# A change to a kernel

A Trainium2 kernel in raw Bass. Each change is traced through the code before it is run; then its result is given, and at the end why.

## The inputs

The reference program's inputs, by name, type and shape:

~~~text
x: float32 [3125, 64]
src: int32 [100000]
dst: int32 [100000]
edge_attr_16: float32 [100000, 16]
edge_attr_32: float32 [100000, 32]
edge_type_3: int32 [100000]
node_type_2: int32 [3125]
L0_gnn_W1: float32 [2, 64, 64]
L0_gnn_b1: float32 [2, 64]
L0_gnn_W2: float32 [2, 64, 64]
L0_gnn_b2: float32 [2, 64]
L0_gnn_W3: float32 [2, 64, 64]
L0_gnn_b3: float32 [2, 64]
L0_gnn_W4: float32 [2, 64, 64]
L0_gnn_b4: float32 [2, 64]
L0_gnn_W5: float32 [3, 16, 64]
L0_gnn_b5: float32 [3, 64]
L1_gnn_We: float32 [32, 64]
L1_gnn_be: float32 [64]
L1_gnn_Wm: float32 [64, 64]
L1_gnn_bm: float32 [64]
~~~

## The kernel

This version passes the check below. Parts that the changes do not touch are left out, as marked.

~~~python
import concourse.bass as bass
from concourse import mybir
from contextlib import ExitStack
N_NODES = 3125
N_EDGES = 100000
C = 64
F0, F1 = 16, 32
T_EDGE = 3
P = 128
NP = 125
NT = N_NODES // NP
CH = 512
TILES = CH // P
CHUNKS = 2 * -(-N_EDGES // (4 * CH))
HALF = CHUNKS * CH
EP = 2 * HALF
ROW = 256
ROWS = EP // ROW
PER_P = EP // P
CUT_ROW = 2 * (HALF - 1)
DUMP = EP
EPS = 1e-7
LN_EPS = 1e-5
GROUPS = 5
BOUNDS = (0, 6, 12, 18, 23, 25)
BATCH = 4
NT_DVE = 8
RING = 8
AHEAD = 8
ZEROS = 28
ZEROS_EARLY = 7
ZEROS_NEXT = 11
FIRST = 6
WHOLE = NP // 16 * 16
BIG = 1e30
EACH = CHUNKS // 2
PAIRS = EACH
SPLIT = 2
KT = (NT + SPLIT - 1) // SPLIT
KHALF = (KT + 1) // 2
PE_J = TILES - 1
PE_EDGES = 2 * P
PAIR_EDGES = 2 * PE_EDGES
RING1 = 4
SLOTS = 4
FEATS1 = 4
ROUND = float(2 ** 23)
MIDDLE = N_NODES // 2
PICK_LEAD = 5
PICK_RING = 6
PICKED = sorted([*range(0, CHUNKS, 2), *range(11, CHUNKS - 2, 6)])
PICKS = len(PICKED)
UNITS = -(-PICKS // 2)
PIECES = [(u * NT + a, u * NT + b) for u in range(PICK_LEAD) for a, b in ((0, KT), (KT, NT))]
AHEAD_PIECES = len(PIECES)
while PIECES[-1][1] < UNITS * NT:
    PIECES.append((PIECES[-1][1], min(UNITS * NT, PICK_LEAD * NT + round(7.3 * (len(PIECES) - AHEAD_PIECES + 1)))))
def gnn_program(nc, t, out):
    f32, bf16, f16, i32 = mybir.dt.float32, mybir.dt.bfloat16, mybir.dt.float16, mybir.dt.int32
    ALU, ACT, AX = mybir.AluOpType, mybir.ActivationFunctionType, mybir.AxisListType
    ctx = ExitStack()
    with ctx:
        def sb(name, shape, dt=f32):
            return ctx.enter_context(nc.sbuf_tensor(name, shape, dt))
        def pb(name, cols):
            return ctx.enter_context(nc.psum_tensor(name, [P, cols], f32))
        def sem(name):
            return ctx.enter_context(nc.semaphore(name))
        def sems(name):
            return [sem(f"{name}_{s}") for s in range(2)]
        def scratch(name, shape, dt=f32):
            return nc.dram_tensor(name, shape, dt).ap()
# ... lines 73 to 78 left out
        d_h24 = scratch("d_h24", [N_NODES, 2 * C])
# ... lines 80 to 95 left out
        w_nodes = sb("w_nodes", [C + 1, 2, 4 * C])
# ... lines 97 to 104 left out
        x_typed = [b[0:C + 1, :, :, :].rearrange("p a i c -> p (a i c)")[:, 0:N_NODES]
                   for b in typed]
        x_sb = sb("x_sb", [NP, NT, C])
        H_all = sb("H", [P, NT, 4 * C])
        H = H_all[0:NP, :, :]
# ... lines 110 to 174 left out
        before, y, down, mexp = h3d, q2_sb, msg, run
        up = [w[:, :, :, :].rearrange("p j h c -> p (j h c)") for w in prob_wide]
        taken = [0]
        def carve(cols):
            taken[0] += cols
            return block1[:, taken[0] - cols:taken[0]]
# ... lines 181 to 192 left out
        slots, parts = ([zeros[:, :].bitcast(f16)[:, b * PAIR_EDGES:(b + 1) * PAIR_EDGES] for b in at]
                        for at in (range(SLOTS), range(SLOTS, SLOTS + 2)))
        hot = [b[0:NP, :].bitcast(bf16).rearrange("p (k e) -> p k e", k=KT) for b in (late_all, edge_lists)]
        table = [ntype_all[:, :].bitcast(bf16)[:, q * 2 * KT * C:(q + 1) * 2 * KT * C].rearrange("p (i c) -> p i c", c=C)
                 for q in range(3)]
        hot0 = hot
# ... lines 199 to 203 left out
        def by_table(ap):
            return ap.rearrange("p i (w c) -> p i w c", w=2)
# ... lines 206 to 214 left out
        squares = (sq, across)
        cut0 = sb("cut0", [NP, C])
        mean = sb("mean", [NP, NT])
        var = sb("var", [NP, NT])
        std = sb("std", [NP, NT])
        rstd = sb("rstd", [NP, NT])
        got1 = H[:, :, 0:2 * C].rearrange("p i (q c) -> p i q c", q=2)
        cut1, mx, dmx, wgt = (b[:, :].bitcast(f32)[:, 0:2 * C].rearrange("p (q c) -> p q c", q=2) for b in le)
        mm, bm_wide = (b[:, :].bitcast(f32)[:, 0:C] for b in sign)
        featsT = [[b[:, 0:BATCH * NP] for b in pair] for pair in (feat, featm)]
        cross_all = prod[1][:, 0:2 * C]
        cross_sums = cross_all[0:NP, :].rearrange("p (q c) -> p q c", q=2)
        base = typed[1][0:NP, 0, :, :]
        wide = [pb(f"wide{s}", 2 * CH) for s in range(2)]
        bank = [pb(f"bank{b}", CH) for b in range(4)]
        q_sum = [wide[0][:, s * CH:(s + 1) * CH] for s in range(2)]
        p_pick = [wide[1][:, s * CH:(s + 1) * CH] for s in range(2)]
        p_inj, p_num, p_prob, p_out0 = bank
        p_m, p_decay, p_out1 = bank[0:3], bank[3], wide[0]
        p_hot = [wide[1][:, s * CH:(s + 1) * CH] for s in range(2)]
        s_const, s_nodes, s_edges = sem("s_const"), sem("s_nodes"), sem("s_edges")
        s_w24, s_w31 = sem("s_w24"), sem("s_w31")
        s_wzero, s_weights, s_ones = sem("s_wzero"), sem("s_weights"), sem("s_ones")
        s_keys, s_iota, s_zeros = sem("s_keys"), sem("s_iota"), sem("s_zeros")
        s_half, s_signs = sem("s_half"), sem("s_signs")
        s_typed, s_proj, s_sel = sem("s_typed"), sem("s_proj"), sem("s_sel")
        s_h24, s_h3, s_rowlists, s_lists = sem("s_h24"), sem("s_h3"), sem("s_rowlists"), sem("s_lists")
        s_row_i, s_end, s_shift = sem("s_row_i"), sem("s_end"), sem("s_shift")
        s_first_i, s_last_i, s_injzero, s_inj = sem("s_first_i"), sem("s_last_i"), sem("s_injzero"), sem("s_inj")
        s_fix, s_fixed, s_mbcol, s_mbps, s_mb_i = sem("s_fix"), sem("s_fixed"), sem("s_mbcol"), sem("s_mbps"), sem("s_mb_i")
        s_vec, s_fix_row = sem("s_vec"), sem("s_fix_row")
# ... lines 246 to 271 left out
        s_feats, s_fT, s_fTsb, s_y = sem("s_feats"), sem("s_fT"), sem("s_fTsb"), sem("s_y")
        block = ctx.enter_context(nc.Block())
        def chunk_of(c):
            return (c % 2, c // 2, c) if 0 <= c < CHUNKS else None
        def nodes_at(g):
            return slice(BOUNDS[g], BOUNDS[g + 1])
        def size(g):
            return BOUNDS[g + 1] - BOUNDS[g]
        def group_of(i):
            return sum(i >= b for b in BOUNDS[1:])
        def batches(g):
            return [(g, n, a, min(a + BATCH, size(g))) for n, a in enumerate(range(0, size(g), BATCH))]
        batches_to = [sum(len(batches(k)) for k in range(g)) for g in range(GROUPS + 1)]
        def tiles_of(c):
            return PE_J if c in PICKED else TILES
        def rows_to(c):
            return sum(16 * 2 * tiles_of(k) for k in range(c % RING, c + 1, RING))
        def rows_of_stage0(b):
            return rows_to(max(range(b, CHUNKS, RING)))
        copies0 = [len(range(s, UNITS, 2)) for s in range(2)]
        slots0 = [16 * len(range(b, UNITS, SLOTS)) for b in range(SLOTS)]
        def columns_of(u):
            return min(2, PICKS - 2 * u) * PE_EDGES
        def rows_of_unit(u):
            first, last = PICKED[2 * u:2 * u + 2][0], PICKED[2 * u:2 * u + 2][-1]
            rows = d_pick[first:last + 1:max(last - first, 1), :].rearrange("(o a) e -> o a e", o=1)
            return rows.to_broadcast([P, columns_of(u) // PE_EDGES, PE_EDGES])
        def piece_of(tile):
            return next(p for p, (a, b) in enumerate(PIECES) if a <= tile < b)
        def first_piece(u):
            return piece_of(u * NT)
        def last_piece(u):
            return piece_of(u * NT + NT - 1)
        hot_base = [len(PIECES), 0]
        def slots_of_unit(u):
            return pick_slots[u % SLOTS][:, 0:columns_of(u)].rearrange("p (a e) -> p a e", e=PE_EDGES)
        def wait(eng, semaphore, count):
            if count > 0:
                eng.wait_ge(semaphore, count)
        row_piece = {5: 0, 6: 1, 7: 2}
        scatter_piece = {0: 3, 6: 4, 12: 5, 18: 6}
        def selected_ahead(eng, p):
            eng.wait_ge(picked[p % 2], p // 2 + 1)
        @block.sync
        def _(sp):
            sp.dma_start(keys[:, :], t["keys"].to_broadcast([NP, ROWS])).then_inc(s_keys, 16)
            sp.dma_start(w_nodes[0:C, :, C:3 * C], t["W24"].rearrange("t f h -> f t h")).then_inc(s_w24, 16)
            sp.dma_start(w_nodes[C:C + 1, :, C:3 * C], t["b24"].rearrange("(a t) h -> a t h", a=1)).then_inc(s_w24, 16)
            sp.dma_start(xT[0:C], t["xT"]).then_inc(s_nodes, 16)
            sp.dma_start(ntype_i[:, :], t["node_type"].to_broadcast([C + 1, N_NODES])).then_inc(s_nodes, 16)
            for name, a, b in (("3", 3 * C, 4 * C), ("1", 0, C)):
                sp.dma_start(w_nodes[0:C, :, a:b], t["W" + name].rearrange("t f h -> f t h")).then_inc(s_w31, 16)
                sp.dma_start(w_nodes[C:C + 1, :, a:b], t["b" + name].rearrange("(a t) h -> a t h", a=1)).then_inc(s_w31, 16)
            all_idx = t["src"].rearrange("(c p) k -> p c k", p=P)
            sp.dma_start(dst_i[:, :], t["dst"].rearrange("a b -> (a b)").rearrange("(p k) -> p k", p=P)).then_inc(s_edges, 16)
# ... lines 327 to 338 left out
            sp.wait_ge(s_nodes, 32)
            sp.wait_ge(s_w24, 32)
            for z in range(ZEROS_EARLY):
                sp.dma_start(flat[z], zeros[:, :]).then_inc(s_injzero, 16)
            sp.wait_ge(s_rowlists, 3)
            for dst, src in ((d_keep, keep_r), (d_pen, pen_r), (d_type, type_r)):
                sp.dma_start(dst.rearrange("a (p b) -> (a p) b", p=P), src[:, :]).then_inc(s_lists, 16)
            sp.wait_ge(s_slot_rows, 4)
            sp.dma_start(d_pick[0:CHUNKS, :], pick_rows).then_inc(s_slots, 16)
            for n, rows in enumerate((d_slot, d_part)):
                sp.dma_start(rows, slot_rows[:, n * PE_EDGES:(n + 1) * PE_EDGES]).then_inc(s_slots, 16)
            sp.wait_ge(s_ones, 3)
            sp.dma_start(d_run0[EP:EP + 1, :], zeros[0:1, 0:C]).then_inc(s_lists, 16)
            sp.dma_start(d_run1[EP:EP + 1, 0:C], ones[0:1, 0:C]).then_inc(s_lists, 16)
            sp.dma_start(d_run1[EP:EP + 1, C:2 * C], zeros[0:1, 0:C]).then_inc(s_lists, 16)
            of_node = d_h24.rearrange("(p i) c -> p i c", i=NT)
            for i, k in ((0, 10), (10, 19), (19, NT)):
                sp.wait_ge(s_sel, k)
                for a, b in ((0, WHOLE), (WHOLE, NP)):
                    sp.dma_start(of_node[a:b, i:k, :], H[a:b, i:k, C:3 * C]).then_inc(s_h24, 16)
            sp.wait_ge(s_slots, 48)
            for u in range(SLOTS):
                sp.dma_start(slots_of_unit(u), rows_of_unit(u)).then_inc(slots_in[u], 16)
            sp.wait_ge(s_wzero, 2)
            for h in range(2):
                b = h * C
                sp.dma_start(w5[b:b + T_EDGE * F0, b:b + C], t["W5"].rearrange("t f h -> (t f) h")).then_inc(s_weights, 16)
                sp.dma_start(w5[b + T_EDGE * F0:b + T_EDGE * (F0 + 1), b:b + C], t["b5"]).then_inc(s_weights, 16)
                sp.dma_start(we[b:b + F1, b:b + C], t["We"]).then_inc(s_weights, 16)
                sp.dma_start(we[b + F1:b + F1 + 1, b:b + C], t["be"]).then_inc(s_weights, 16)
            sp.dma_start(wm[0:C, :], t["Wm"]).then_inc(s_weights, 16)
            sp.dma_start(wm[C:P, :], t["ident"][C:P, C:P]).then_inc(s_weights, 16)
            for z in range(ZEROS_EARLY, ZEROS_NEXT):
                sp.dma_start(flat[z], zeros[:, :]).then_inc(s_injzero, 16)
            for z in range(ZEROS_NEXT, ZEROS):
                sp.dma_start(flat[z], zeros[:, :]).then_inc(s_injzero, 16)
            def load_features0(s, r, of_edge):
                wait(sp, masked[s], r)
                for h in range(2):
                    sp.dma_start(types[s][h * C:(h + 1) * C, :],
                                 d_type[:, bass.ds(of_edge[h], CH)].to_broadcast([C, CH])).then_inc(feat_in[s], 16)
                    sp.dma_start(feat[s][h * C:h * C + T_EDGE * F0, :],
                                 t["ea16x3T"][:, bass.ds(of_edge[h], CH)]).then_inc(feat_in[s], 16)
            def load_keep(s, r, of_edge):
                wait(sp, keep_copied[s], r)
                wait(sp, h3_ready[s], r)
                for h in range(2):
                    sp.dma_start(keep[s][h * C:(h + 1) * C, :],
                                 d_keep[:, bass.ds(of_edge[h], CH)].to_broadcast([C, CH])).then_inc(keep_in[s], 16)
            def load_inj(s, r, of_inj):
                wait(sp, injT[s], r)
                sp.dma_start(inj[s][:, :, :], d_inj[bass.ds(of_inj, 2 * CH), :]
                             .rearrange("(p j h) c -> p j (h c)", j=TILES, h=2)).then_inc(inj_in[s], 16)
            def halves(c):
                return [c * CH, c * CH + HALF]
# ... lines 394 to 397 left out
            def load_pick(u):
                sp.wait_ge(hot_ready[0], last_piece(u - SLOTS) + 1)
                sp.dma_start(slots_of_unit(u), rows_of_unit(u)).then_inc(slots_in[u % SLOTS], 16)
# ... lines 401 to 420 left out
            def load_slots(u):
                if u >= SLOTS:
                    sp.wait_ge(hot_ready[u % 2], hot_base[u % 2] + 2 * ((u - SLOTS) // 2 + 1))
                sp.dma_start(slots[u % SLOTS], d_slot[2 * u:2 * u + 2, :].rearrange("(o a) e -> o (a e)", o=1)
                             .to_broadcast([P, PAIR_EDGES])).then_inc(slots_in[u % SLOTS], 16)
            def load_parts(u):
                sp.wait_ge(own_ready[u % 2], copies0[u % 2] + u // 2)
                sp.dma_start(parts[u % 2], d_part[2 * u:2 * u + 2, :].rearrange("(o a) e -> o (a e)", o=1)
                             .to_broadcast([P, PAIR_EDGES])).then_inc(parts_in[u % 2], 16)
# ... lines 430 to 436 left out
            def load_features1(c):
                if c >= FEATS1:
                    sp.wait_ge(z_ready[c % 2], (c - FEATS1) // 2 + 1)
                for h in range(2):
                    sp.dma_start(feat1[c % FEATS1][h * C:h * C + F1, :],
                                 t["ea32T"][:, bass.ds(halves(c)[h], CH)]).then_inc(feat1_in[c % FEATS1], 16)
            def load_pen(s, r, of_edge):
                sp.wait_ge(s_lists, 96)
                wait(sp, before_ready[s], r)
                for h in range(2):
                    sp.dma_start(keep[s][h * C:(h + 1) * C, :],
                                 d_pen[:, bass.ds(of_edge[h], CH)].to_broadcast([C, CH])).then_inc(keep_in[s], 16)
# ... lines 449 to 474 left out
        def _(pool):
            pool.iota(node_i[:, :], pattern=[[1, NT]], base=0, channel_multiplier=NT).then_inc(s_iota, 1)
            pool.iota(lane_i[:, :], pattern=[[0, 1]], base=0, channel_multiplier=HALF).then_inc(s_iota, 1)
            pool.iota(slot_i[:, :], pattern=[[1, KT]], base=0, channel_multiplier=KT).then_inc(s_iota, 1)
            pool.iota(pick_i[:, :], pattern=[[1, NT]], base=0, channel_multiplier=NT).then_inc(s_iota, 1)
            pool.wait_ge(s_iota, 4)
            pool.memset(xT[C:C + 1], 1.0).then_inc(s_iota, 1)
            pool.wait_ge(s_iota, 5)
            pool.memset(w5[:, :], 0.0).then_inc(s_wzero, 1)
            pool.memset(we[:, :], 0.0).then_inc(s_wzero, 1)
            for s in range(2):
                pool.memset(feat[s][:, :], 1.0).then_inc(s_ones, 1)
            pool.memset(ones[:, :], 1.0).then_inc(s_ones, 1)
            for i in range(NT):
                if i in (0, 4, NT_DVE):
                    pool.wait_ge(s_row_i, min(i, NT_DVE) // 4 + 1)
                pool.indirect_dma_start(out=found_all[:, i, :], out_offset=None, in_=t["dst"],
                                        in_offset=bass.IndirectOffsetOnAxis(ap=row_i[:, i:i + 1], axis=0)).then_inc(s_got[group_of(i)], 16)
            def gather0(c):
                if c in (0, RING):
                    pool.wait_ge(s_idx[c // RING], 16)
                if c == 2:
                    pool.wait_ge(s_end, 1)
                if c == 3:
                    pool.wait_ge(s_shift, 1)
                if c == 4:
                    pool.wait_ge(s_mbps, 1)
                if c == 5:
                    pool.wait_ge(s_h3, 1)
                if c in row_piece:
                    selected_ahead(pool, row_piece[c])
                if c >= RING:
                    pool.wait_ge(q2_ready[c % 2], (c - RING) // 2 + 1)
                for h in range(2):
                    for j in range(tiles_of(c)):
                        at = h * TILES + j
                        pool.indirect_dma_start(out=ring[c % RING][:, j, h, :], out_offset=None, in_=d_h24,
                                                in_offset=bass.IndirectOffsetOnAxis(ap=idx[:, c, at:at + 1], axis=0)).then_inc(got_rows[c % RING], 16)
            def gather1(c):
                if c >= RING1:
                    pool.wait_ge(z_ready[c % 2], (c - RING1) // 2 + 1)
                for h in range(2):
                    for j in range(PE_J):
                        at = h * TILES + j
                        pool.indirect_dma_start(out=rows1[c % RING1][:, j, h, :], out_offset=None, in_=d_x1,
                                                in_offset=bass.IndirectOffsetOnAxis(ap=idx[:, c, at:at + 1], axis=0)).then_inc(got_rows[c % RING1], 16)
            pool.wait_ge(s_h24, 16 * 6)
            for c in range(AHEAD):
                gather0(c)
# ... lines 524 to 538 left out
                                        in_offset=bass.IndirectOffsetOnAxis(ap=last_i[:, i:i + 1], axis=0)).then_inc(s_got[group_of(i)], 16)
            pool.wait_ge(s_x1_out, 2 * 16 * GROUPS)
            for c in range(CHUNKS):
                gather1(c)
            pool.wait_ge(s_mb_i, 1)
            for s in range(2):
                pool.wait_ge(max_out[s], 32 * (CHUNKS // 2))
            for q, of_edge in ((1, d_before), (2, d_own)):
                pool.indirect_dma_start(out=max_ab[:, q:q + 1], out_offset=None, in_=of_edge,
                                        in_offset=bass.IndirectOffsetOnAxis(ap=mb_i[:, 0:1], axis=0)).then_inc(s_mb, 16)
            for s in range(2):
                pool.wait_ge(stored[s], 16 * 2 * EACH)
            pool.indirect_dma_start(out=cross_all, out_offset=None, in_=d_run1,
                                    in_offset=bass.IndirectOffsetOnAxis(ap=cross_i[:, 0:1], axis=0)).then_inc(s_fix, 16)
            for i in range(NT):
                pool.indirect_dma_start(out=H_all[:, i, 0:2 * C], out_offset=None, in_=d_run1,
                                        in_offset=bass.IndirectOffsetOnAxis(ap=last1_i[:, i:i + 1], axis=0)).then_inc(s_got[group_of(i)], 16)
        @block.scalar
        def _(act):
            act.wait_ge(s_half, 1)
            act.wait_ge(s_keys, 16)
            for n, i in enumerate(range(NT_DVE, NT)):
                if n >= 2:
                    act.wait_ge(s_signs, n - 1)
                act.activation(sign[n % 2][:, :], keys[:, :], ACT.Sign, bias=node_half[:, i:i + 1],
                               accum_out=full_rows[:, i:i + 1]).then_inc(s_signs, 1)
            for i in range(NT):
                act.wait_ge(s_proj, i + 1)
                act.activation(H[:, i, :], bank[i % 4][0:NP, 0:4 * C], ACT.Copy).then_inc(s_sel, 1)
            act.wait_ge(s_sel, NT)
            act.activation(by_table(table0[0]), H_by_table, ACT.Copy).then_inc(s_rounded, 1)
            act.wait_ge(s_left, 1)
            act.activation(table0[1], left0, ACT.Copy).then_inc(s_rounded, 1)
            def exponents(s, r, c):
                act.wait_ge(diff_ready[s], r + 1)
                act.activation(expo[s][:, :, :, :], diff[s][:, :, :, :], ACT.Exp).then_inc(exps_ready[s], 1)
            def widen(s, r, c):
                act.wait_ge(prob_ready[s], r + 1)
                wait(act, probT[s], r)
                act.activation(prob_wide[s][:, :, :, :], prob[s][:, :, :, :].to_broadcast([P, TILES, 2, C]),
                               ACT.Copy).then_inc(wide_ready[s], 1)
            def copy_keep(s, r, c):
                act.wait_ge(keep_in[s], 32 * (r + 1))
                wait(act, run_ready[s], r)
                act.activation(keep_late[s][:, :], keep[s][:, :], ACT.Copy).then_inc(keep_copied[s], 1)
            def copy_q2(s, r, c):
                act.wait_ge(q2_ready[s], r + 1)
                wait(act, msg_ready[s], r)
                act.activation(q2_sb[s][:, :], q_sum[s], ACT.Copy).then_inc(q2_copied[s], 1)
            def copy_picked(u):
                act.wait_ge(picked[1], u + 1)
                if u >= PICK_RING:
                    for c in PICKED[2 * (u - PICK_RING):2 * (u - PICK_RING) + 2]:
                        act.wait_ge(q2_ready[c % 2], c // 2 + 1)
                to, of = (b[:, 0:columns_of(u)].rearrange("p (n h e) -> p n h e", h=2, e=P) for b in (picked_sb[u % PICK_RING], p_pick[u % 2]))
                for which in range(2):
                    for h in range(2):
                        ins = act.activation(to[h * C:(h + 1) * C, :, which, :], of[which * C:(which + 1) * C, :, h, :], ACT.Copy)
                ins.then_inc(own_ready[u % 2], 1)
            def store0(s, r, c):
                act.wait_ge(runT[s], r + 1)
                wait(act, stored[s], 16 * r)
                act.activation(stage0[s][:, :, :].rearrange("p j c -> p (j c)"), p_out0[:, :], ACT.Copy).then_inc(staged[s], 1)
                act.wait_ge(staged[s], r + 1)
                act.dma_start(d_run0[bass.ds(2 * CH * c, 2 * CH), :].rearrange("(p j h) c -> p j (h c)", j=TILES, h=2),
                              stage0[s][:, :, :]).then_inc(stored[s], 16)
# ... lines 605 to 615 left out
            for work, back in ((exponents, 3), (copy_keep, 2), (widen, 3), (copy_q2, 2), (store0, 4), (exponents, 2), (widen, 2),
                               (copy_keep, 1), (copy_q2, 1), (exponents, 1), (store0, 3), (widen, 1), (store0, 2), (store0, 1)):
                work(*chunk_of(CHUNKS - back))
            def square_and_root(g, first):
                at = nodes_at(g)
                sq = squares[first > 0]
                if first:
                    act.wait_ge(s_y, g + 1)
                    src = wide[g % 2][0:NP, 0:size(g) * C].rearrange("p (i c) -> p i c", c=C)
                else:
                    act.wait_ge(s_square, g + 1)
                    src = centred[:, at, :]
                act.activation(sq[:, at, :], src, ACT.Square).then_inc(s_squared, 1)
                act.wait_ge(s_var, first + g + 1)
                act.activation(std[:, at], var[:, at], ACT.Sqrt).then_inc(s_sqrt, 1)
            for g in range(GROUPS):
                square_and_root(g, 0)
            act.wait_ge(s_x1, GROUPS)
            act.activation(table[0][:, 0:NT, :], x1, ACT.Copy).then_inc(s_rounded, 1)
            act.wait_ge(s_left, 3)
            act.activation(table[1][:, 0:NT, :], across, ACT.Copy).then_inc(s_rounded, 1)
            def messages(s, r, c):
                act.wait_ge(z_ready[s], r + 1)
                if c >= 3:
                    act.wait_ge(max_out[1 - s], 32 * ((c - 3) // 2 + 1))
                act.activation(relu[c % 3][C:P, :], p_m[c % 3][C:P, :], ACT.Relu).then_inc(own_relu[s], 1)
                act.wait_ge(own_relu[s], r + 1)
                act.activation(p_m[c % 3][:, :], p_m[c % 3][:, :], ACT.Relu).then_inc(relu_ready[s], 1)
            def decays(s, r, c):
                act.wait_ge(y_ready[s], r + 1)
                act.activation(up[s], y[s][:, :], ACT.Relu).then_inc(updown_ready[s], 1)
                act.activation(down[s][:, :], y[s][:, :], ACT.Relu, scale=-1.0).then_inc(updown_ready[s], 1)
                wait(act, n_run[s], r)
                act.wait_ge(updown_ready[s], 2 * r + 2)
                act.activation(expm[s][:, :], down[s][:, :], ACT.Exp, scale=-1.0).then_inc(expm_ready[s], 1)
            def decay(s, r, c):
                if c > 0:
                    act.wait_ge(n_run[1 - s], r + s)
                act.activation(p_decay[:, :], up[s], ACT.Exp, scale=-1.0).then_inc(decay_ready[s], 1)
            def store_max(s, r, c):
                act.wait_ge(own_relu[s], r + 1)
                for of_edge, values in ((d_before, before[s][C:P, :]), (d_own, relu[c % 3][C:P, :])):
                    act.dma_start(of_edge.rearrange("(c e) a -> c (e a)", c=C)[:, bass.ds(c * CH, CH)],
                                  values).then_inc(max_out[s], 16)
            def store1(s, r, c):
                act.wait_ge(stored[s], 16 * (EACH + r))
                for q in range(2):
                    act.wait_ge(runT[s], EACH + 2 * r + q + 1)
                    act.activation(stage1[s][:, :, :, q, :], p_out1[:, q * CH:(q + 1) * CH].rearrange("p (j h c) -> p j h c", j=TILES, h=2),
                                   ACT.Copy).then_inc(staged[s], 1)
                act.wait_ge(staged[s], EACH + 2 * r + 2)
                act.dma_start(d_run1[bass.ds(2 * CH * c, 2 * CH), :].rearrange("(p j h) c -> p (j h c)", j=TILES, h=2),
                              stage1[s][:, :, :, :, :].rearrange("p j h q c -> p (j h q c)")).then_inc(stored[s], 16)
# ... lines 669 to 679 left out
            act.activation(wgt[:, :, :], dmx[:, :, :], ACT.Exp).then_inc(s_wgt, 1)
            for g in range(GROUPS):
                if g >= 2:
                    act.wait_ge(s_y, g - 1)
                for _, n, a, b in batches(g):
                    act.wait_ge(s_fT, batches_to[g] + n + 1)
                    act.activation(featsT[g % 2][n][:, 0:(b - a) * NP], bank[n][:, 0:(b - a) * NP], ACT.Copy).then_inc(s_fTsb, 1)
                square_and_root(g, GROUPS)
        @block.tensor
        def _(pe):
            pe.wait_ge(s_w24, 32)
            pe.wait_ge(s_w31, 64)
            for i in range(NT):
                if i in (0, FIRST):
                    pe.wait_ge(s_typed, 4 if i else 2)
                if i >= 4:
                    pe.wait_ge(s_sel, i - 3)
                for k in range(2):
                    ins = pe.matmul(bank[i % 4][0:NP, 0:4 * C], x_typed[k][:, i * NP:(i + 1) * NP], w_nodes[:, k, :],
                                    start=(k == 0), stop=(k == 1))
                ins.then_inc(s_proj, 1)
            pe.wait_ge(s_sel, NT)
            pe.wait_ge(s_const, 16 * 5)
            pe.wait_ge(s_end, 1)
            pe.matmul(wide[0][0:NP, 0:1], shift, end[:, NT - 1:NT], start=True, stop=True).then_inc(s_shift, 1)
            pe.wait_ge(s_ones, 3)
            pe.wait_ge(s_mbcol, 1)
            pe.matmul(bank[2][:, 0:1], ones[:, :], mb_col[:, :], start=True, stop=True).then_inc(s_mbps, 1)
            for i in range(NT):
                ins = pe.matmul(bank[0][0:1, 0:C], mid_mask[:, i:i + 1], H[:, i, 3 * C:4 * C], start=(i == 0), stop=(i == NT - 1))
            ins.then_inc(s_h3, 1)
            pe.wait_ge(s_weights, 16 * 10)
            pe.wait_ge(s_mb_i, 1)
            def add_rows(s, c, which):
                rows = [ring[c % RING][:, j, :, :].rearrange("p h c -> p (h c)") for j in range(TILES)]
                for j in range(tiles_of(c)):
                    ins = pe.matmul(q_sum[s][:, j:CH:TILES], rows[j][:, which:4 * C:2], ident[:, :], is_transpose=True,
                                    start=False, stop=True, skip_group_check=True)
                if c in PICKED:
                    n = PICKED.index(c)
                    at = n % 2 * PE_EDGES + which * P
                    ins = pe.matmul(q_sum[s][:, PE_J:CH:TILES], ident[:, :], picked_sb[n // 2 % PICK_RING][:, at:at + P],
                                    start=False, stop=True, skip_group_check=True)
                return ins
            def pick0(p):
                pe.wait_ge(hot_ready[0], p + 1)
                for tile in range(*PIECES[p]):
                    u, k = divmod(tile, NT)
                    s, b, cols = u % 2, int(k >= KT), columns_of(u)
                    if k == 0:
                        wait(pe, own_ready[s], u // 2)
                    for n in range(3):
                        ins = pe.matmul(p_pick[s][:, 0:cols], table0[n][:, k, :], hot0[b][:, k - b * KT, 0:cols],
                                        start=(k == 0 and n == 0), stop=(k == NT - 1 and n == 2), skip_group_check=True)
                    if k in (KT - 1, NT - 1):
                        ins.then_inc(picked[b], 1)
            def project0(s, r, c):
                pe.wait_ge(masked[s], r + 1)
                wait(pe, q2_copied[s], r)
                pe.matmul(q_sum[s], w5[:, :], featm[s][:, :], start=True, stop=True)
                pe.wait_ge(got_rows[c % RING], rows_to(c))
                if c in PICKED:
                    n = PICKED.index(c)
                    pe.wait_ge(own_ready[n // 2 % 2], n // 4 + 1)
                add_rows(s, c, 1).then_inc(q4_ready[s], 1)
            def turn_inj(s, r, c):
                pe.wait_ge(inj_in[s], 16 * (r + 1))
                if c > 0:
                    pe.wait_ge(h3_ready[1 - s], r + s)
                for j in range(TILES):
                    ins = pe.matmul(p_inj[:, j:CH:TILES], inj[s][:, j, :], ident[:, :], is_transpose=True,
                                    start=True, stop=True)
                ins.then_inc(injT[s], 1)
            def difference(s, r, c):
                pe.wait_ge(prod_ready[s], r + 1)
                add_rows(s, c, 0).then_inc(q2_ready[s], 1)
            def numerator(s, r, c):
                pe.wait_ge(prod_ready[s], r + 1)
                if c > 0:
                    pe.wait_ge(score_ready[1 - s], r + s)
                for j in range(TILES):
                    ins = pe.matmul(p_num[:, j * P:(j + 1) * P], prod[s][:, j:CH:TILES], ident[:, :], is_transpose=True,
                                    start=True, stop=True)
                ins.then_inc(num_ready[s], 1)
            def turn_prob(s, r, c):
                pe.wait_ge(wide_ready[s], r + 1)
                if c > 0:
                    pe.wait_ge(run_ready[1 - s], r + s)
                for j in range(TILES):
                    ins = pe.matmul(p_prob[:, j:CH:TILES], prob_wide[s][:, j, :, :].rearrange("p h c -> p (h c)"), ident[:, :],
                                    is_transpose=True, start=True, stop=True)
                ins.then_inc(probT[s], 1)
            def turn_run(s, r, c):
                pe.wait_ge(run_ready[s], r + 1)
                if c > 0:
                    pe.wait_ge(staged[1 - s], r + s)
                for j in range(TILES):
                    ins = pe.matmul(p_out0[:, j * P:(j + 1) * P], run[s][:, j:CH:TILES], ident[:, :], is_transpose=True,
                                    start=True, stop=True)
                ins.then_inc(runT[s], 1)
# ... lines 780 to 807 left out
            def pick(u, half):
                s = u % 2
                pe.wait_ge(hot_ready[s], hot_base[s] + 2 * (u // 2) + half + 1)
                if half == 0:
                    pe.wait_ge(own_ready[s], copies0[s] + u // 2)
                for k in range(half * KHALF, KT if half else KHALF):
                    for q in range(3):
                        ins = pe.matmul(p_hot[s], table[q][:, SPLIT * k:SPLIT * (k + 1), :].rearrange("p b c -> p (b c)"), hot[s][:, k, :],
                                        start=(k == 0 and q == 0), stop=(k == KT - 1 and q == 2), skip_group_check=True)
                if half:
                    ins.then_inc(picked[s], 1)
            def turn1(s, r, c):
                for q, (src, ready) in enumerate(((run_s[s], s_run[s]), (run_n[s], n_run[s]))):
                    pe.wait_ge(ready, r + 1)
                    if c > 0:
                        pe.wait_ge(staged[1 - s], EACH + 2 * (r + s) - 1 + q)
                    for j in range(TILES):
                        ins = pe.matmul(p_out1[:, q * CH + j * P:q * CH + (j + 1) * P], src[:, j:CH:TILES], ident[:, :],
                                        is_transpose=True, start=True, stop=True)
                    ins.then_inc(runT[s], 1)
# ... lines 828 to 845 left out
            for g in range(GROUPS):
# ... lines 847 to 855 left out
                for _, n, a, b in batches(g):
                    pe.wait_ge(s_fTsb, batches_to[g] + n + 1)
                    for k in range(a, b):
                        ins = pe.matmul(wide[g % 2][0:NP, k * C:(k + 1) * C], featsT[g % 2][n][:, (k - a) * NP:(k - a + 1) * NP], wm[:, :],
                                        start=True, stop=True)
                ins.then_inc(s_y, 1)
        @block.vector
        def _(dve):
            linked = [0]
            def then(ins):
                linked[0] += 1
                ins.then_inc(s_vec, 1)
                dve.wait_ge(s_vec, linked[0])
            def nodes_of(ap):
                return ap.unsqueeze(2).to_broadcast([NP, ap.shape[1], C])
            def channels_of(ap, tiles=NT):
                return ap.unsqueeze(1).to_broadcast([NP, tiles, C])
            def edge_row(edge):
                then(dve.tensor_scalar(in_row[:, :], edge[:, :], float(HALF), float(1 - 2 * HALF), ALU.is_ge, ALU.mult))
                then(dve.scalar_tensor_tensor(tmp_n[:, :], edge[:, :], 2.0, in_row[:, :], ALU.mult, ALU.add))
# ... lines 876 to 894 left out
            def typed_features(a, b):
                for k in range(2):
                    to = x_typed[k][:, a * NP:b * NP].rearrange("c (i p) -> c i p", p=NP)
                    of_type, of_x = (src.rearrange("c (p i) -> c i p", i=NT)[:, a:b, :] for src in (ntype_i, xT))
                    dve.scalar_tensor_tensor(to, of_type, float(k), of_x, ALU.is_equal, ALU.mult).then_inc(s_typed, 1)
# ... lines 900 to 919 left out
            def rounded(ap):
                then(dve.tensor_scalar(ap, ap, ROUND, None, ALU.add))
                then(dve.tensor_scalar(ap, ap, -ROUND, None, ALU.add))
            dve.wait_ge(s_const, 16 * 5)
            edge = [b[:, :, PE_J:2 * TILES:TILES].rearrange("c p h -> c h p") for b in src_rows]
            def part(ap, b):
                return ap.rearrange("c (h p) -> c h p", h=2)[:, :, b * C:(b + 1) * C]
# ... lines 927 to 933 left out
            rounded(pair_of)
            dve.scalar_tensor_tensor(slot_rows[:, 0:PE_EDGES], whole, float(KT), pair_of, ALU.mult, ALU.add).then_inc(s_slot_rows, 1)
            dve.scalar_tensor_tensor(slot_rows[:, PE_EDGES:2 * PE_EDGES], pair_of, -2.0, rest, ALU.mult, ALU.add).then_inc(s_slot_rows, 1)
            then(dve.tensor_scalar(pick_of[:, :], pick_i[0:NP, :], float(-MIDDLE), None, ALU.add))
# ... lines 938 to 969 left out
            dve.wait_ge(s_h3, 1)
            dve.tensor_copy(fix[0:1, :], bank[0][0:1, 0:C]).then_inc(s_fix_row, 1)
            dve.wait_ge(s_mbps, 1)
            dve.tensor_scalar(cross_i[:, :], bank[2][:, 0:1], 2.0, 1.0, ALU.mult, ALU.add)
            dve.tensor_tensor(mb_i[:, :], bank[2][0:C, 0:1], lane[:, :], ALU.add).then_inc(s_mb_i, 1)
            then(dve.tensor_tensor(last_row[:, :], last_row[:, :], has_edges[:, :], ALU.mult))
            then(dve.tensor_scalar(last_i[0:NP, :], last_row[:, :], float(EP), None, ALU.add))
# ... lines 977 to 986 left out
            def one_hot0(p):
                for tile in range(*PIECES[p]):
                    u, k = divmod(tile, NT)
                    b, cols = int(k >= KT), columns_of(u)
                    if k == 0:
                        dve.wait_ge(slots_in[u % SLOTS], 16 * (u // SLOTS + 1))
                    if k in (0, KT):
                        wait(dve, picked[b], u)
                    ins = dve.tensor_scalar(hot0[b][:, k - b * KT, 0:cols], pick_slots[u % SLOTS][0:NP, 0:cols], pick_of[:, k:k + 1], None, ALU.is_equal)
                ins.then_inc(hot_ready[0], 1)
            def score_parts(s, r, c):
                dve.wait_ge(num_ready[s], r + 1)
                dve.tensor_reduce(score[s][:, :, :, :].rearrange("p j h a -> p (j h a)"), p_num[:, :].rearrange("p (e c) -> p e c", c=C),
                                  AX.X, ALU.add).then_inc(score_ready[s], 1)
                dve.wait_ge(score_ready[s], r + 1)
                wait(dve, exps_ready[s], r)
                dve.tensor_tensor(diff[s][:, :, :, :], score[s][:, :, :, :], top[s], ALU.subtract).then_inc(diff_ready[s], 1)
            def mask(s, r, c):
                dve.wait_ge(feat_in[s], 16 * 4 * (r + 1))
                wait(dve, q4_ready[s], r)
                dve.scalar_tensor_tensor(featm[s][:, :], types[s][:, :], type_of_row[:, :], feat[s][:, :],
                                         ALU.is_equal, ALU.mult).then_inc(masked[s], 1)
            def expand(s, r, c):
                dve.wait_ge(keep_in[s], 32 * (r + 1))
                dve.wait_ge(injT[s], r + 1)
                if c > 0:
                    dve.wait_ge(h3_ready[1 - s], r + s)
                dve.tensor_tensor_scan(h3d[s][:, :], keep[s][:, :], p_inj[:, :], h3d[1 - s][:, CH - 1:CH],
                                       ALU.mult, ALU.add).then_inc(h3_ready[s], 1)
            def products(s, r, c):
                dve.wait_ge(h3_ready[s], r + 1)
                dve.wait_ge(q4_ready[s], r + 1)
                wait(dve, num_ready[s], r)
                dve.scalar_tensor_tensor(prod[s][:, :], h3d[s][:, :], 0.25, q_sum[s], ALU.mult, ALU.mult).then_inc(prod_ready[s], 1)
            def probabilities(s, r, c):
                dve.wait_ge(exps_ready[s], r + 1)
                dve.reciprocal(inv[s][:, :, :, :], total[s]).then_inc(softmax_step[s], 1)
                dve.wait_ge(softmax_step[s], r + 1)
                wait(dve, wide_ready[s], r)
                dve.tensor_tensor(prob[s][:, :, :, :], expo[s][:, :, :, :], inv[s][:, :, :, :], ALU.mult).then_inc(prob_ready[s], 1)
            def message_sums(s, r, c):
                dve.wait_ge(probT[s], r + 1)
                dve.wait_ge(q2_copied[s], r + 1)
                dve.tensor_tensor(p_prob[:, :], p_prob[:, :], q2_sb[s][:, :], ALU.mult).then_inc(msg_ready[s], 1)
                dve.wait_ge(msg_ready[s], r + 1)
                dve.wait_ge(keep_copied[s], r + 1)
                if c > 0:
                    dve.wait_ge(run_ready[1 - s], r + s)
                wait(dve, runT[s], r)
                dve.tensor_tensor_scan(run[s][:, :], keep_late[s][:, :], p_prob[:, :], run[1 - s][:, CH - 1:CH],
                                       ALU.mult, ALU.add).then_inc(run_ready[s], 1)
# ... lines 1038 to 1045 left out
            for work, back in ((score_parts, 3), (mask, 1), (expand, 2), (products, 2), (probabilities, 3), (message_sums, 4),
                               (score_parts, 2), (expand, 1), (probabilities, 2), (message_sums, 3), (products, 1),
                               (message_sums, 2), (score_parts, 1), (probabilities, 1), (message_sums, 1)):
                work(*chunk_of(CHUNKS - back))
            def normalise(src, g, first):
                at = nodes_at(g)
                dve.wait_ge(s_squared, first + g + 1)
                then(dve.tensor_reduce(var[:, at], squares[first > 0][:, at, :], AX.X, ALU.add))
                dve.tensor_scalar(var[:, at], var[:, at], 1.0 / C, LN_EPS, ALU.mult, ALU.add).then_inc(s_var, 1)
                dve.wait_ge(s_sqrt, first + g + 1)
                then(dve.reciprocal(rstd[:, at], std[:, at]))
                return dve.tensor_tensor(x1[:, at, :], src, nodes_of(rstd[:, at]), ALU.mult)
            def layer_norm(src, g):
                at = nodes_at(g)
                then(dve.tensor_reduce(mean[:, at], src, AX.X, ALU.add))
                then(dve.tensor_scalar(mean[:, at], mean[:, at], 1.0 / C, None, ALU.mult))
                dve.tensor_tensor(centred[:, at, :], src, nodes_of(mean[:, at]), ALU.subtract).then_inc(s_square, 1)
                return normalise(centred[:, at, :], g, 0)
# ... lines 1064 to 1069 left out
            def one_hot(u, half):
                s = u % 2
                if half == 0:
                    dve.wait_ge(slots_in[u % SLOTS], slots0[u % SLOTS] + 16 * (u // SLOTS + 1))
                    dve.wait_ge(picked[s], UNITS + u // 2)
                for k in range(half * KHALF, KT if half else KHALF):
                    ins = dve.tensor_scalar(hot[s][:, k, :], slots[u % SLOTS][0:NP, :], slot_of[0:NP, k:k + 1], None, ALU.is_equal)
                ins.then_inc(hot_ready[s], 1)
            def of_part(u):
                s = u % 2
                dve.wait_ge(parts_in[s], 16 * (u // 2 + 1))
                dve.wait_ge(picked[s], UNITS + u // 2 + 1)
                wait(dve, z_ready[1], u - 1)
                dve.scalar_tensor_tensor(own[s], parts[s], half_sum[:, 1:2], p_hot[s], ALU.is_equal, ALU.mult).then_inc(own_ready[s], 1)
            for q in range(3):
                then(dve.memset(table[q][:, NT:, :], 0.0))
            for u in range(2):
                for half in range(2):
                    one_hot(u, half)
            dve.wait_ge(s_sel, NT)
            dve.wait_ge(s_fixed, 48)
            then(dve.tensor_tensor(acc[:, :, :], x_sb[:, :, :], H[:, :, 0:C], ALU.add))
            dve.wait_ge(s_cut, 16)
            then(dve.tensor_tensor(across, channels_of(cut0[:, :]), nodes_of(cross[:, :]), ALU.mult))
            dve.tensor_tensor(acc[:, :, :], acc[:, :, :], across, ALU.add).then_inc(s_ones1, 1)
            dve.wait_ge(s_ones1, 1)
            for g in range(GROUPS):
                at = nodes_at(g)
                dve.wait_ge(s_got[g], 2 * 16 * size(g))
                then(dve.tensor_tensor(acc[:, at, :], acc[:, at, :], got0[:, at, :], ALU.add))
                layer_norm(acc[:, at, :], g).then_inc(s_x1, 1)
            dve.wait_ge(s_x1, GROUPS)
            dve.wait_ge(s_rounded, 3)
            dve.tensor_tensor(across, x1, table[0][:, 0:NT, :], ALU.subtract).then_inc(s_left, 1)
            dve.wait_ge(s_rounded, 4)
            dve.tensor_tensor(table[2][:, 0:NT, :], across, table[1][:, 0:NT, :], ALU.subtract).then_inc(s_left, 1)
            def maxima(s, r, c):
# ... lines 1107 to 1109 left out
                if c > 0:
                    dve.wait_ge(before_ready[1 - s], r + s)
                    dve.scalar_tensor_tensor(before[s][:, 0:1], p_m[(c - 1) % 3][:, CH - 1:CH], before[1 - s][:, CH - 1:CH],
                                             keep[s][:, 0:1], ALU.max, ALU.add).then_inc(first_ready[s], 1)
                else:
                    dve.tensor_copy(before[s][:, 0:1], keep[s][:, 0:1]).then_inc(first_ready[s], 1)
                dve.wait_ge(first_ready[s], r + 1)
# ... lines 1117 to 1121 left out
            def summands(s, r, c):
                dve.wait_ge(expm_ready[s], r + 1)
                dve.wait_ge(before_ready[s], r + 1)
                dve.scalar_tensor_tensor(mexp[s][:, :], p_m[c % 3][:, :], EPS, expm[s][:, :],
                                         ALU.add, ALU.mult).then_inc(mexp_ready[s], 1)
# ... lines 1127 to 1178 left out
            def features_of(g):
                at = nodes_at(g)
                dve.wait_ge(s_got[g], 3 * 16 * size(g))
                then(dve.reciprocal(acc[:, at, :], got1[:, at, 0, :]))
                then(dve.tensor_tensor(acc[:, at, :], got1[:, at, 1, :], acc[:, at, :], ALU.mult))
                dve.tensor_tensor(sum1[:, at, :], base[:, at, :], acc[:, at, :], ALU.add).then_inc(s_feats, 1)
            def normalised(g):
                dve.wait_ge(s_y, g + 1)
                normalise(wide[g % 2][0:NP, 0:size(g) * C].rearrange("p (i c) -> p i c", c=C), g, GROUPS).then_inc(s_x1, 1)
            for g in range(GROUPS):
                features_of(g)
# ... lines 1190 to 1192 left out
def kernel(x, src, dst, edge_attr_16, edge_attr_32, edge_type_3, node_type_2,
# ... lines 1194 to 1198 left out
    def padded(a, value):
        return np.concatenate([np.asarray(a), np.full(EP - N_EDGES, value, np.int32)])
    def features(a):
        a = np.asarray(a).T
        return np.concatenate([a, np.zeros((a.shape[0], EP - N_EDGES), a.dtype)], axis=1)
# ... lines 1204 to 1229 left out
    for name, a in arrays.items():
        a = np.ascontiguousarray(a)
        feed[f"in_{name}"] = a
        aps[name] = nc.dram_tensor(f"in_{name}", a.shape, mybir.dt.from_np(a.dtype), kind="ExternalInput").ap()
    out = nc.dram_tensor("out", (N_NODES, C), mybir.dt.float32, kind="ExternalOutput").ap()
# ... lines 1235 to 1237 left out
~~~

## The check

Each version is built for the chip and then run in the instruction-level simulator with its race detector on. The run must end, and the outputs must be finite and agree with the reference within bounds. A version can fail by a data race, a semaphore race, a deadlock, NaN or inf, wrong values, a read of memory that it has not written, or a refusal by the build. The simulator fills memory that was never written with NaN and refuses most reads of bytes that still belong to an earlier tile.

## Change 1, to the kernel above

~~~diff
--- before.py
+++ after.py
@@ -227,6 +227,8 @@
         base = typed[1][0:NP, 0, :, :]
         wide = [pb(f"wide{s}", 2 * CH) for s in range(2)]
         bank = [pb(f"bank{b}", CH) for b in range(4)]
+        p_proj = [b[0:NP, n * 4 * C:(n + 1) * 4 * C] for b, cols in ((wide[0], 2 * CH), (wide[1], 2 * CH), *((b, CH) for b in bank))
+                  for n in range(cols // (4 * C))]
         q_sum = [wide[0][:, s * CH:(s + 1) * CH] for s in range(2)]
         p_pick = [wide[1][:, s * CH:(s + 1) * CH] for s in range(2)]
         p_inj, p_num, p_prob, p_out0 = bank
@@ -308,6 +310,7 @@
         def wait(eng, semaphore, count):
             if count > 0:
                 eng.wait_ge(semaphore, count)
+        of_node = d_h24.rearrange("(p i) c -> p i c", i=NT)
         row_piece = {5: 0, 6: 1, 7: 2}
         scatter_piece = {0: 3, 6: 4, 12: 5, 18: 6}
         def selected_ahead(eng, p):
@@ -351,11 +354,6 @@
             sp.dma_start(d_run0[EP:EP + 1, :], zeros[0:1, 0:C]).then_inc(s_lists, 16)
             sp.dma_start(d_run1[EP:EP + 1, 0:C], ones[0:1, 0:C]).then_inc(s_lists, 16)
             sp.dma_start(d_run1[EP:EP + 1, C:2 * C], zeros[0:1, 0:C]).then_inc(s_lists, 16)
-            of_node = d_h24.rearrange("(p i) c -> p i c", i=NT)
-            for i, k in ((0, 10), (10, 19), (19, NT)):
-                sp.wait_ge(s_sel, k)
-                for a, b in ((0, WHOLE), (WHOLE, NP)):
-                    sp.dma_start(of_node[a:b, i:k, :], H[a:b, i:k, C:3 * C]).then_inc(s_h24, 16)
             sp.wait_ge(s_slots, 48)
             for u in range(SLOTS):
                 sp.dma_start(slots_of_unit(u), rows_of_unit(u)).then_inc(slots_in[u], 16)
@@ -488,6 +486,8 @@
             for i in range(NT):
                 if i in (0, 4, NT_DVE):
                     pool.wait_ge(s_row_i, min(i, NT_DVE) // 4 + 1)
+                if i in (12, 19):
+                    pool.wait_ge(s_proj, i - 4)
                 pool.indirect_dma_start(out=found_all[:, i, :], out_offset=None, in_=t["dst"],
                                         in_offset=bass.IndirectOffsetOnAxis(ap=row_i[:, i:i + 1], axis=0)).then_inc(s_got[group_of(i)], 16)
             def gather0(c):
@@ -551,6 +551,8 @@
             pool.indirect_dma_start(out=cross_all, out_offset=None, in_=d_run1,
                                     in_offset=bass.IndirectOffsetOnAxis(ap=cross_i[:, 0:1], axis=0)).then_inc(s_fix, 16)
             for i in range(NT):
+                if i == BOUNDS[4]:
+                    pool.wait_ge(s_y, 2)
                 pool.indirect_dma_start(out=H_all[:, i, 0:2 * C], out_offset=None, in_=d_run1,
                                         in_offset=bass.IndirectOffsetOnAxis(ap=last1_i[:, i:i + 1], axis=0)).then_inc(s_got[group_of(i)], 16)
         @block.scalar
@@ -564,7 +566,12 @@
                                accum_out=full_rows[:, i:i + 1]).then_inc(s_signs, 1)
             for i in range(NT):
                 act.wait_ge(s_proj, i + 1)
-                act.activation(H[:, i, :], bank[i % 4][0:NP, 0:4 * C], ACT.Copy).then_inc(s_sel, 1)
+                act.activation(H[:, i, :], p_proj[i % len(p_proj)], ACT.Copy).then_inc(s_sel, 1)
+                for first, behind in ((0, 10), (10, 19), (19, NT)):
+                    if i == behind - 1:
+                        act.wait_ge(s_sel, behind)
+                        for a, b in ((0, WHOLE), (WHOLE, NP)):
+                            act.dma_start(of_node[a:b, first:behind, :], H[a:b, first:behind, C:3 * C]).then_inc(s_h24, 16)
             act.wait_ge(s_sel, NT)
             act.activation(by_table(table0[0]), H_by_table, ACT.Copy).then_inc(s_rounded, 1)
             act.wait_ge(s_left, 1)
@@ -692,10 +699,10 @@
             for i in range(NT):
                 if i in (0, FIRST):
                     pe.wait_ge(s_typed, 4 if i else 2)
-                if i >= 4:
-                    pe.wait_ge(s_sel, i - 3)
+                if i >= len(p_proj):
+                    pe.wait_ge(s_sel, i - len(p_proj) + 1)
                 for k in range(2):
-                    ins = pe.matmul(bank[i % 4][0:NP, 0:4 * C], x_typed[k][:, i * NP:(i + 1) * NP], w_nodes[:, k, :],
+                    ins = pe.matmul(p_proj[i % len(p_proj)], x_typed[k][:, i * NP:(i + 1) * NP], w_nodes[:, k, :],
                                     start=(k == 0), stop=(k == 1))
                 ins.then_inc(s_proj, 1)
             pe.wait_ge(s_sel, NT)
~~~

### Trace

1. The hunks in order.
- `p_proj` is a new list of PSUM views, 256 fp32 columns wide, over `wide[0]`, `wide[1]` and `bank[0..3]`.
- `of_node` moves to block scope.
- SP loses three waits on `s_sel` (10, 19, 25) and six stores of `H` into `d_h24`.
- Pool gains `wait_ge(s_proj, i - 4)` at i = 12 and 19, and later `wait_ge(s_y, 2)` at i = `BOUNDS[4]` = 23.
- ACT copies from `p_proj[i % 16]` and issues the six stores, with `s_h24` increments.
- PE writes `p_proj[i % 16]` and waits on `s_sel` only from i = 16.

2. Slot geometry. `4 * C` = 256. `wide[0]` has 1024 columns, so n = 0..3; `wide[1]` gives 4 more; each `bank` gives 2. The total is 4 + 4 + 8 = 16. A slot takes 256 × 4 = 1024 bytes and never crosses a 2 KiB bank, so each matmul output is legal. The comprehension takes `cols` from the tuple and `n` from the inner loop, and both are bound. Partitions are 0:125. Two consecutive slots, 2m and 2m+1, share one physical bank and all four quadrants. Before the change each tile had a bank alone: `bank[i % 4][0:NP, 0:4 * C]`.

3. Does a neighbour's `start=True` destroy a finished tile? For i = 1, k = 0 clears the written bits of the bank that also holds tile 0. Tile 0's group (k = 0, 1) was issued earlier on PE, and the Trainium skill's TensorE page says matmuls complete in program order. The PSUM page says only bits are cleared, not data. Tile 1's k = 1 finds its own bits set and adds. Values stay right.

4. Is the reuse of one slot ordered? At i = 16, `pe.wait_ge(s_sel, 16 - 16 + 1)` is `s_sel >= 1`, so ACT has copied tile 0 out of slot 0. At i = 20 it is `s_sel >= 5`, tile 4 from slot 4. At i = 24 it is 9, tile 8 from slot 8. By address, every rewrite follows its read.

5. Is the reuse ordered by bank? First trips: PE finishes tile 0 and increments `s_proj` to 1. ACT, past its Sign work, passes `act.wait_ge(s_proj, 1)` and reads `wide[0][0:125, 0:256]`. PE at i = 1 has no `s_sel` wait, because 1 < 16, and writes `wide[0][0:125, 256:512]`. Both lie in the first 2 KiB bank of `wide[0]`, partitions 0..124. The only earlier stall is `s_typed >= 2` at i = 0; at FIRST = 6 it is `s_typed >= 4`.

6. Could ACT happen always to be late enough? ACT first runs 25 − 8 = 17 Sign activations, so PE may have filled slots 0..5 by then. The later trips remove that escape. PE at i = 16 waits for `s_sel >= 1` and writes columns 0:256 of `wide[0]`. ACT, having just incremented `s_sel` to 1, proceeds to tile 1 in columns 256:512 of the same bank; its `s_proj >= 2` was met long before. Neither instruction waits on the other. At i = 18, `s_sel >= 3` releases PE into slot 2 while ACT reads slot 3; at i = 24, `s_sel >= 9` releases slot 8 while ACT reads slot 9, both in `bank[0]`. The even trips from 16 to 24 all have this pairing. If ACT is early instead, step 5 gives it.

7. Do disjoint columns excuse it? The PSUM page says a TensorE write and a ScalarE read on the same bank and quadrant collide even at disjoint columns, and that ordering must be kept per bank, not per address. No semaphore line orders this pair. This is a PSUM bank conflict.

8. The stores on ACT. At i = 9, `act.wait_ge(s_sel, 10)` waits for ACT's own ten copies before reading `H[..., 0:10, C:3*C]`; at i = 18 it is 19, at i = 24 it is 25. The ranges 0:10, 10:19 and 19:25 cover all tiles. Six increments of 16 meet Pool's `pool.wait_ge(s_h24, 16 * 6)`. Source and destination are fp32, so an HWDGE copy from ACT needs no cast.

9. The removed SP waits. SP formerly could not reach `slots_of_unit(u)` or the weight loads before `s_sel >= 25`. Now `s_slots >= 48` alone precedes the slot loads, and `s_wzero >= 2` precedes `w5` and `we`, which follows the Pool memsets. Whether `pick_slots` shares bytes with a buffer still in use is decided in lines left out, so nothing is concluded from it. `wm` is not written by any printed memset.

10. Can the new Pool waits close a cycle? i = 12 needs `s_proj >= 8`, so PE needs `s_typed >= 4` and no `s_sel` wait. i = 19 needs `s_proj >= 15`, tiles 0..14, again with no `s_sel` wait. The DVE code before `typed_features` is partly left out; in the printed lines PE needs nothing from the later `found_all` gathers. `s_proj` is incremented by PE alone, in order, so the waits are unambiguous.

11. The `s_y` wait. Pool gathers tiles 0..22 first, which fills `s_got[0..3]`. `s_y >= 2` needs PE's groups 0 and 1, fed by `features_of(0)` and `features_of(1)`, whose waits are on `s_got[0]` and `s_got[1]`. ACT's copy for group 1 has no `s_y` wait of its own, since g >= 2 is needed; the one ahead of it on ACT, in `square_and_root` for group 0, is `s_y >= 1`, which needs only PE's group 0. No printed line makes groups 0 or 1 need group 4, so this closes.

12. Other uses of the newly occupied banks. PE's shift matmul into `wide[0]` follows `pe.wait_ge(s_sel, NT)`, and so do `bank[2]`, `bank[0]` and the later `q_sum` and `p_pick`. All projection reads are complete by then.

13. Weighing. Values, slot reuse by address and semaphore counts hold. The one fault found is the sharing of a bank by two tiles in flight, met during projection, before any output exists. It would stay hidden only if the detector compares byte ranges and not banks, which leaves real room for a pass. The expected first failure is a PSUM bank conflict between PE's matmul into one half and ACT's Copy from the other.

Verdict before the run: it fails with a data race (chance of passing: 42 in 100).

### Result

The version failed with a data race.

~~~text
PsumBankConflict: PSUM bank conflict (core 0): Activation READ(wide0) and the earlier PE WRITE(wide0) both use PSUM bank 0, partitions 0-31, and nothing orders them: the earlier instruction is PE instruction #4 and engine Activation is only synchronized with PE instructions through #2.
Prior Instruction I-10635 :  PE Matmult out=[dt.float32@wide0_set+256:[[1024, 125], [1, 256]]] in=[dt.float32@w_nodes_set+256:[[512, 65], [1, 256]], dt.float32@typed1_set+125:[[3200, 65], [1, 125]]] start_tensor_calc=False stop_tensor_calc=True tile_size=(128, 128) tile_position=(0, 0)  update:S[s_proj]++1
Current Instruction I-6478 : ACT Activation wait:S[s_proj]>=1 out=[dt.float32@H_set:[[6400, 125], [1, 256]]] in=[dt.float32@wide0_set:[[1024, 125], [1, 256]], 0, 1, 0] func=ActivationFunctionType.Copy  update:S[s_sel]++1
~~~

## Trying a fix

Step 5 found it: ACT's I-6478, released by `s_proj>=1`, reads `wide0` columns 0:256 while PE's I-10635 writes from column 256, tile 1's k = 1, in bank 0. One `p_proj` view per bank lets the existing `s_sel` wait order whole banks, at every slot pair.

~~~diff
--- before.py
+++ after.py
@@ -228,6 +228,6 @@
         wide = [pb(f"wide{s}", 2 * CH) for s in range(2)]
         bank = [pb(f"bank{b}", CH) for b in range(4)]
-        p_proj = [b[0:NP, n * 4 * C:(n + 1) * 4 * C] for b, cols in ((wide[0], 2 * CH), (wide[1], 2 * CH), *((b, CH) for b in bank))
-                  for n in range(cols // (4 * C))]
+        p_proj = [b[0:NP, n * CH:n * CH + 4 * C] for b, cols in ((wide[0], 2 * CH), (wide[1], 2 * CH), *((b, CH) for b in bank))
+                  for n in range(cols // CH)]
         q_sum = [wide[0][:, s * CH:(s + 1) * CH] for s in range(2)]
         p_pick = [wide[1][:, s * CH:(s + 1) * CH] for s in range(2)]
~~~

`p_proj` now has eight views in eight banks. From tile 8, PE waits for `s_sel >= i - 7`, so the bank's previous copy has ended. Pool's `s_proj >= 15` now also needs `s_sel >= 7`, which no printed line ties back to Pool's later gathers. The remaining risk is a second fault behind the first: left-out aliases of the buffers that SP now loads earlier, or the order around `s_y`. A pass is more likely than not. Chance of passing: 80 in 100.

The patched version passed the check.

The pass bears out that one bank per tile removes the conflict: the reported pair is still not ordered, but it now lies in two banks. The patch cures the fault: bank reuse now waits for the previous tile's copy. It gives up half of the 16 slots, so PE can be eight tiles ahead of ACT's copies, while the ACT stores and the Pool waits stay. The pass bears on the left-out aliases and the `s_y` order only in the simulator; the patched version was not run on a chip.

## Why change 1 failed

The deciding rule is in the message and in the Trainium skill's PSUM page: accesses are ordered by bank and quadrant. Before the change each tile had its own bank through `bank[i % 4]`, rewritten only after `s_sel` reached i - 3.

That page measured a TensorE write against a ScalarE read raising `PSUM_COLLISION` with wrong read data, so a chip could do the same if the two overlap in time. This kernel was not run on a chip.

The trace in hindsight. The forecast before the run was right. Step 5 decided it, with the very pair reported; step 7 supplied the rule.

Step 5, "The only earlier stall is `s_typed >= 2`", is false: `pe.wait_ge(s_w24, 32)` and `pe.wait_ge(s_w31, 64)` stand before the loop. Step 9, "`s_slots >= 48` alone precedes the slot loads", is false: SP also passed waits such as `s_rowlists` >= 3, `s_slot_rows` >= 4 and `s_ones` >= 3.

The result settles step 13's doubt: between two engines in PSUM, the checker compares banks and quadrants, not byte ranges. The later pairs of step 6 were not reached. Step 9 left the sharing of `pick_slots` to unseen lines; the patched version does not restore the SP waits on `s_sel`, and it passes. Steps 10 and 11 rested partly on left-out DVE and PE lines.

To carry over. When a change packs two matmul outputs into one PSUM bank, check that every read of one half by another engine is ordered against every matmul into the other half that touches the same quadrants, whichever of the two comes first, at the first fill as well as at reuse. A wait that orders the slot's own columns does not by itself order the bank.
